# Mixture prologue: layer norm, transposes and router logits unrolled and software-pipelined, with the first weight splits moved behind the router's exponentials

A Trainium2 kernel in raw Bass, reviewed for correctness before it was run.

## The reference

~~~python
import numpy as np
import jax
import jax.numpy as jnp
def _softmax(x, axis=-1):
    return jax.nn.softmax(x, axis=axis)
def _gelu(x):
    return jax.nn.gelu(x, approximate=True)
def _silu(x):
    return jax.nn.silu(x)
def _sigmoid(x):
    return jax.nn.sigmoid(x)
def _layernorm(x, axis=-1, eps=1e-05):
    m = jnp.mean(x, axis=axis, keepdims=True)
    v = jnp.var(x, axis=axis, keepdims=True)
    return (x - m) / jnp.sqrt(v + eps)
def _scatter_add(tgt, idx, src, axis=0):
    return tgt.at[idx].add(src)
def _segment_sum(src, seg, n):
    return jax.ops.segment_sum(src, seg, n)
kernel_name = 'mk_decoder_preln_d1_seqx_r8_d22f24'
def setup_inputs(seed: int=0):
    np.random.seed(seed)
    _w = jnp.asarray
    def _rec_inputs():
        import jax
        import jax.numpy as jnp
        _rk = jax.random.key(seed)
        x = 7.22e-05 + 1 * jax.random.normal(jax.random.fold_in(_rk, 1), (16, 128, 256), jnp.float32)
        _lenS = 128 - jax.random.randint(jax.random.fold_in(_rk, 7), (16,), 0, max(1, 128 // 4) + 1, jnp.int32)
        _lenS2 = 128 - jax.random.randint(jax.random.fold_in(_rk, 8), (16,), 0, max(1, 128 // 4) + 1, jnp.int32)
        _ctx_1024P = jax.random.normal(jax.random.fold_in(_rk, 11), (16, 16, 128), jnp.float32)
        _ctx_1024c = jax.random.dirichlet(jax.random.fold_in(_rk, 511), 0.3 * jnp.ones((16,), jnp.float32), (16, 128))
        _ctx_1024t = jnp.einsum('bsk,bkd->bsd', _ctx_1024c, _ctx_1024P)
        _ctx_1024t = _ctx_1024t * jax.lax.rsqrt(jnp.mean(jnp.square(_ctx_1024t)) + 1e-12) * 0.953939
        ctx_1024 = -1.39393e-06 + 0.999914 * (_ctx_1024t + 0.3 * jax.random.normal(jax.random.fold_in(_rk, 611), (16, 128, 128), jnp.float32))
        fside_BxSx2_0 = jax.random.uniform(jax.random.fold_in(_rk, 12), (16, 128, 2), jnp.float32, 0.0, 0.999707)
        return (x, ctx_1024, fside_BxSx2_0)
    x, ctx_1024, fside_BxSx2_0 = _rec_inputs()
    def _L0_attn_setup():
        import jax, jax.numpy as jnp
        import numpy as np
        H = 16
        D_MODEL = 256
        HEAD_DIM = D_MODEL // H
        B, S = (4, 256)
        key = jax.random.key(seed)
        ks = jax.random.split(key, 9)
        std = D_MODEL ** (-0.5)
        hidden_states = jax.random.normal(ks[0], (B, S, D_MODEL), dtype=jnp.float32)
        q_w = jax.random.normal(ks[1], (H * HEAD_DIM, D_MODEL), dtype=jnp.float32) * std
        k_w = jax.random.normal(ks[2], (HEAD_DIM, D_MODEL), dtype=jnp.float32) * std
        v_w = jax.random.normal(ks[3], (HEAD_DIM, D_MODEL), dtype=jnp.float32) * std
        o_w = jax.random.normal(ks[4], (D_MODEL, H * HEAD_DIM), dtype=jnp.float32) * std
        q_b = jnp.zeros((H * HEAD_DIM,), dtype=jnp.float32)
        k_b = jnp.zeros((HEAD_DIM,), dtype=jnp.float32)
        v_b = jnp.zeros((HEAD_DIM,), dtype=jnp.float32)
        o_b = jnp.zeros((D_MODEL,), dtype=jnp.float32)
        return {'hidden_states': hidden_states, 'q_w': q_w, 'q_b': q_b, 'k_w': k_w, 'k_b': k_b, 'v_w': v_w, 'v_b': v_b, 'o_w': o_w, 'o_b': o_b}
    _L0_attn_all = _L0_attn_setup()
    _L0_attn_in = {k: v for k, v in _L0_attn_all.items() if k in ('q_w', 'q_b', 'k_w', 'k_b', 'v_w', 'v_b', 'o_w', 'o_b')}
    del _L0_attn_all
    def _L0_xattn_setup():
        import jax, jax.numpy as jnp
        import numpy as np
        DIM = 256
        CTX_DIM = 128
        N_HEADS = 32
        HEAD_DIM = DIM // N_HEADS
        POS_DIM = 2
        B, N, CTXN = (2, 256, 256)
        ROPE_BASE = 10000.0
        def apply_axial_rope(x, pos):
            b, n, h, d = x.shape
            p = pos.shape[-1]
            dpa = d // p
            half = dpa // 2
            freqs = ROPE_BASE ** (-jnp.arange(half, dtype=x.dtype) / half)
            ang = pos[..., :, None] * freqs
            cos = jnp.cos(ang)[:, :, None, :, :]
            sin = jnp.sin(ang)[:, :, None, :, :]
            xr = x.reshape(b, n, h, p, half, 2)
            x1, x2 = (xr[..., 0], xr[..., 1])
            out = jnp.stack([x1 * cos - x2 * sin, x1 * sin + x2 * cos], axis=-1)
            return out.reshape(b, n, h, d)
        key = jax.random.key(seed)
        ks = jax.random.split(key, 8)
        x = jax.random.normal(ks[0], (B, N, DIM), jnp.float32)
        ctx = jax.random.normal(ks[1], (B, CTXN, CTX_DIM), jnp.float32)
        pos_map = jax.random.uniform(ks[2], (B, N, POS_DIM), jnp.float32)
        ctx_pos_map = jax.random.uniform(ks[3], (B, CTXN, POS_DIM), jnp.float32)
        Wq = jax.random.normal(ks[4], (DIM, DIM), jnp.float32) / np.sqrt(DIM)
        Wkv = jax.random.normal(ks[5], (CTX_DIM, 2 * DIM), jnp.float32) / np.sqrt(CTX_DIM)
        Wout = jax.random.normal(ks[6], (DIM, DIM), jnp.float32) / np.sqrt(DIM)
        bout = jnp.zeros((DIM,), jnp.float32)
        return {'x': x, 'ctx': ctx, 'pos_map': pos_map, 'ctx_pos_map': ctx_pos_map, 'Wq': Wq, 'Wkv': Wkv, 'Wout': Wout, 'bout': bout}
    _L0_xattn_all = _L0_xattn_setup()
    _L0_xattn_in = {k: v for k, v in _L0_xattn_all.items() if k in ('Wq', 'Wkv', 'Wout', 'bout')}
    del _L0_xattn_all
    def _L0_ffn_setup():
        import jax, jax.numpy as jnp
        import numpy as np
        B, S, H = (2, 256, 256)
        E, K = (16, 4)
        I_MOE, I_SH = (176, 704)
        key = jax.random.key(seed)
        ks = jax.random.split(key, 9)
        def w(k, shape, fan_in):
            return jax.random.normal(k, shape, jnp.float32) * fan_in ** (-0.5)
        return {'hidden_states': jax.random.normal(ks[0], (B, S, H), jnp.float32), 'router_w': w(ks[1], (E, H), H), 'w_gate': w(ks[2], (E, H, I_MOE), H), 'w_up': w(ks[3], (E, H, I_MOE), H), 'w_down': w(ks[4], (E, I_MOE, H), I_MOE), 'sh_gate': w(ks[5], (H, I_SH), H), 'sh_up': w(ks[6], (H, I_SH), H), 'sh_down': w(ks[7], (I_SH, H), I_SH), 'sh_gate_w': w(ks[8], (H, 1), H)}
    _L0_ffn_all = _L0_ffn_setup()
    _L0_ffn_in = {k: v for k, v in _L0_ffn_all.items() if k in ('router_w', 'w_gate', 'w_up', 'w_down', 'sh_gate', 'sh_up', 'sh_down', 'sh_gate_w')}
    del _L0_ffn_all
    return {'x': x, 'ctx_1024': ctx_1024, 'fside_BxSx2_0': fside_BxSx2_0, 'L0_attn_q_w': _L0_attn_in['q_w'], 'L0_attn_q_b': _L0_attn_in['q_b'], 'L0_attn_k_w': _L0_attn_in['k_w'], 'L0_attn_k_b': _L0_attn_in['k_b'], 'L0_attn_v_w': _L0_attn_in['v_w'], 'L0_attn_v_b': _L0_attn_in['v_b'], 'L0_attn_o_w': _L0_attn_in['o_w'], 'L0_attn_o_b': _L0_attn_in['o_b'], 'L0_xattn_Wq': _L0_xattn_in['Wq'], 'L0_xattn_Wkv': _L0_xattn_in['Wkv'], 'L0_xattn_Wout': _L0_xattn_in['Wout'], 'L0_xattn_bout': _L0_xattn_in['bout'], 'L0_ffn_router_w': _L0_ffn_in['router_w'], 'L0_ffn_w_gate': _L0_ffn_in['w_gate'], 'L0_ffn_w_up': _L0_ffn_in['w_up'], 'L0_ffn_w_down': _L0_ffn_in['w_down'], 'L0_ffn_sh_gate': _L0_ffn_in['sh_gate'], 'L0_ffn_sh_up': _L0_ffn_in['sh_up'], 'L0_ffn_sh_down': _L0_ffn_in['sh_down'], 'L0_ffn_sh_gate_w': _L0_ffn_in['sh_gate_w']}
def reference(x, ctx_1024, fside_BxSx2_0, L0_attn_q_w, L0_attn_q_b, L0_attn_k_w, L0_attn_k_b, L0_attn_v_w, L0_attn_v_b, L0_attn_o_w, L0_attn_o_b, L0_xattn_Wq, L0_xattn_Wkv, L0_xattn_Wout, L0_xattn_bout, L0_ffn_router_w, L0_ffn_w_gate, L0_ffn_w_up, L0_ffn_w_down, L0_ffn_sh_gate, L0_ffn_sh_up, L0_ffn_sh_down, L0_ffn_sh_gate_w):
    import jax
    import jax.numpy as jnp
    def _L0_attn_ref(hidden_states, q_w, q_b, k_w, k_b, v_w, v_b, o_w, o_b):
        import jax, jax.numpy as jnp
        import numpy as np
        H = 16
        D_MODEL = 256
        HEAD_DIM = D_MODEL // H
        B, S = (4, 256)
        b, s, _ = hidden_states.shape
        q = (hidden_states @ q_w.T + q_b).reshape(b, s, H, HEAD_DIM)
        k = hidden_states @ k_w.T + k_b
        v = hidden_states @ v_w.T + v_b
        scores = jnp.einsum('bqhd,bkd->bhqk', q, k) / HEAD_DIM ** 0.5
        causal = jnp.triu(jnp.ones((s, s), dtype=bool), k=1)
        scores = jnp.where(causal[None, None], -jnp.inf, scores)
        attn = jax.nn.softmax(scores.astype(jnp.float32), axis=-1).astype(q.dtype)
        out = jnp.einsum('bhqk,bkd->bqhd', attn, v).reshape(b, s, H * HEAD_DIM)
        return out @ o_w.T + o_b
    def _L0_xattn_ref(x, ctx, pos_map, ctx_pos_map, Wq, Wkv, Wout, bout):
        import jax, jax.numpy as jnp
        import numpy as np
        DIM = 256
        CTX_DIM = 128
        N_HEADS = 32
        HEAD_DIM = DIM // N_HEADS
        POS_DIM = 2
        B, N, CTXN = (2, 256, 256)
        ROPE_BASE = 10000.0
        def apply_axial_rope(x, pos):
            b, n, h, d = x.shape
            p = pos.shape[-1]
            dpa = d // p
            half = dpa // 2
            freqs = ROPE_BASE ** (-jnp.arange(half, dtype=x.dtype) / half)
            ang = pos[..., :, None] * freqs
            cos = jnp.cos(ang)[:, :, None, :, :]
            sin = jnp.sin(ang)[:, :, None, :, :]
            xr = x.reshape(b, n, h, p, half, 2)
            x1, x2 = (xr[..., 0], xr[..., 1])
            out = jnp.stack([x1 * cos - x2 * sin, x1 * sin + x2 * cos], axis=-1)
            return out.reshape(b, n, h, d)
        b, n, _ = x.shape
        ctx_n = ctx.shape[1]
        q = (x @ Wq).reshape(b, n, N_HEADS, HEAD_DIM)
        k, v = jnp.split(ctx @ Wkv, 2, axis=-1)
        k = k.reshape(b, ctx_n, N_HEADS, HEAD_DIM)
        v = v.reshape(b, ctx_n, N_HEADS, HEAD_DIM)
        q = apply_axial_rope(q, pos_map)
        k = apply_axial_rope(k, ctx_pos_map)
        scale = 1.0 / np.sqrt(HEAD_DIM).astype(np.float32)
        logits = jnp.einsum('bqhd,bkhd->bhqk', q, k) * scale
        w = jax.nn.softmax(logits, axis=-1)
        attn = jnp.einsum('bhqk,bkhd->bqhd', w, v)
        attn = attn.reshape(b, n, N_HEADS * HEAD_DIM)
        return attn @ Wout + bout
    def _L0_ffn_ref(hidden_states, router_w, w_gate, w_up, w_down, sh_gate, sh_up, sh_down, sh_gate_w):
        import jax, jax.numpy as jnp
        import numpy as np
        B, S, H = (2, 256, 256)
        E, K = (16, 4)
        I_MOE, I_SH = (176, 704)
        orig = hidden_states.shape
        h = hidden_states.reshape(-1, orig[-1])
        N = h.shape[0]
        logits = h @ router_w.T
        probs = jax.nn.softmax(logits.astype(jnp.float32), axis=-1)
        top_vals, top_idx = jax.lax.top_k(probs, K)
        top_vals = top_vals / jnp.maximum(top_vals.sum(-1, keepdims=True), 1e-09)
        top_vals = top_vals.astype(h.dtype)
        comb = jnp.zeros((N, E), h.dtype).at[jnp.arange(N)[:, None], top_idx].add(top_vals)
        g = jnp.einsum('nh,ehi->eni', h, w_gate)
        u = jnp.einsum('nh,ehi->eni', h, w_up)
        y = jnp.einsum('eni,eih->enh', jax.nn.silu(g) * u, w_down)
        routed = jnp.einsum('enh,ne->nh', y, comb)
        shared = jax.nn.silu(h @ sh_gate) * (h @ sh_up) @ sh_down
        sg = jax.nn.sigmoid(h @ sh_gate_w)
        return (routed + sg * shared).reshape(orig)
    x = x + _L0_attn_ref(_layernorm(x, axis=-1), L0_attn_q_w, L0_attn_q_b, L0_attn_k_w, L0_attn_k_b, L0_attn_v_w, L0_attn_v_b, L0_attn_o_w, L0_attn_o_b)
    x = x + _L0_xattn_ref(_layernorm(x, axis=-1), ctx_1024, fside_BxSx2_0, fside_BxSx2_0, L0_xattn_Wq, L0_xattn_Wkv, L0_xattn_Wout, L0_xattn_bout)
    x = x + _L0_ffn_ref(_layernorm(x, axis=-1), L0_ffn_router_w, L0_ffn_w_gate, L0_ffn_w_up, L0_ffn_w_down, L0_ffn_sh_gate, L0_ffn_sh_up, L0_ffn_sh_down, L0_ffn_sh_gate_w)
    return x
_drawn_inputs = setup_inputs
def setup_inputs(seed=0):
    import zlib
    import numpy as np
    out = dict(_drawn_inputs(seed))
    spreads = {'L0_attn_q_b': (0.0, 0.1),
     'L0_attn_k_b': (0.0, 0.1),
     'L0_attn_v_b': (0.0, 0.1),
     'L0_attn_o_b': (0.0, 0.1),
     'L0_xattn_bout': (0.0, 0.1)}
    factors = {}
    for name, (base, spread) in spreads.items():
        noise = np.random.default_rng([zlib.crc32(name.encode()), seed]).standard_normal(out[name].shape)
        drawn = base * np.exp(spread * noise) if base else spread * noise
        out[name] = jnp.asarray(drawn.astype(out[name].dtype))
    for name, factor in factors.items():
        out[name] = (out[name] * factor).astype(out[name].dtype)
    return out
~~~

## The kernel before

This version passed the check below.

Parts that the change does not touch are left out, as marked.

~~~python
from contextlib import ExitStack
import concourse.bass as bass
from concourse import mybir
F32 = mybir.dt.float32
F32R = mybir.dt.float32r
BF16 = mybir.dt.bfloat16
ALU = mybir.AluOpType
ACT = mybir.ActivationFunctionType
AX = mybir.AxisListType
P = 128
NB = 16
D = 256
KC = D // P
UH = 16
HD_A = 16
HD_B = 8
NH_B = 32
CTX = 128
EPS = 1e-5
MASKED = -1e30
SLOTS = 4
MROW = 96
VW = 32
STACK_DMAS = 6
NE, TOPK, FE = 16, 4, 176
NSH = 4
FH = (NE + NSH) * FE
TOK = NB * P
TT = 512
NT = TOK // TT
CA, CB = 5, 6
CG = CA + CB
UG = CG * NT
NG = 2
NU = NG * UG + CB * NT
RAW = CB * P
LASTC = FH - (FH // P) * P
FREQ1 = 10000.0 ** -0.5
TWO_PI_HI = 6.28125
TWO_PI_LO = 2 * 3.141592653589793 - 6.28125
ROUND = 1.5 * 2 ** 23
PI_IN = 3.1415925
# ... lines 43 to 58 left out
def prepare(nc, io, g, tmp):
    def sb(name, shape, dt=F32):
        return tmp.enter_context(nc.sbuf_tensor(name, shape, dt))
    def sem(name):
        return tmp.enter_context(nc.semaphore(name))
# ... lines 64 to 226 left out
def self_attention(nc, g, tmp):
    def sb(name, shape, dt=F32):
        return tmp.enter_context(nc.sbuf_tensor(name, shape, dt))
    def sem(name):
        return tmp.enter_context(nc.semaphore(name))
# ... lines 232 to 260 left out
    AHEAD = 4
    def at(j, c):
        return 4 * j + c, c % SLOTS, j + c // SLOTS
    with nc.Block() as block:
# ... lines 265 to 362 left out
        def _(act):
            def step(j, c):
# ... lines 365 to 381 left out
                if valid(j, c + 1, NB):
                    b, s, _ = at(j, c + 1)
                    act.wait_ge(mT_done, b + 1)
                    if not (isinstance(b, int) and b < 2):
                        _, s_2, r_2 = at(j, c - 1)
                        act.wait_ge(mrow_in[s_2], 16 * (r_2 + 1))
                    nc.scalar.copy(mT[:, s % 2, :], acc[0:32, 384:512]).then_inc(mT_out, 1)
                exps(1)
                if valid(j, c + AHEAD, NB):
                    b, s, _ = at(j, c + AHEAD)
                    p = s % 2
                    act.wait_ge(trx_done, b + 1)
                    nc.scalar.copy(xnT[:, p].rearrange("p k t -> p (k t)"), mid[:, 0:D]).then_inc(xnT_done, 1)
                    act.wait_ge(proj_done, b + 1)
                    need(act, q_split, b - 1)
# ... lines 397 to 401 left out
                    nc.scalar.activation(kf[:, p, :], mid[0:96, 256:384], ACT.Identity, bias=g["qkb"][0:96, 2:3])
                    nc.scalar.copy(v[:, s, 0:HD_A], mid[:, 384:400]).then_inc(qkv_out, 1)
            steps(act, step, -AHEAD, 1, 2, NB)
        @block.tensor
        def _(pe):
            def step(j, c):
# ... lines 408 to 461 left out
                if pm:
# ... lines 463 to 466 left out
                    nc.tensor.matmul(acc[0:32, 384:512], mxs[:, (sl2 + 1) % 2].rearrange("p a h -> p (a h)"), g["nident"][:],
                                     start=True, stop=True).then_inc(mT_done, 1)
                shifted(1)
                if done:
# ... lines 471 to 475 left out
                if ahead:
                    pe.wait_ge(xn_done, b3 + 1)
                    need(pe, qkv_out, b3)
                    need(pe, x_added, b3 - AHEAD)
                    for k in range(KC):
                        last = nc.tensor.transpose(mid[:, P * k:P * k + P], xn[:, sl3 % 2, P * k:P * k + P], g["ident"][:])
                    last.then_inc(trx_done, 1)
                scores(3)
                values(1)
                if ahead:
# ... lines 486 to 492 left out
                    for k in range(KC):
                        nc.tensor.matmul(mid[:, 384:400], xnT[:, sl3 % 2, k, :], g["wvT"][:, k, :], start=(k == 0), stop=False)
                    nc.tensor.matmul(mid[:, 384:400], g["ones_row"][:], g["vb_row"][:], start=False, stop=True).then_inc(proj_done, 1)
            steps(pe, step, -AHEAD, 1, 2, NB)
def cross_attention(nc, io, g, tmp):
    def sb(name, shape, dt=F32):
        return tmp.enter_context(nc.sbuf_tensor(name, shape, dt))
    def sem(name):
        return tmp.enter_context(nc.semaphore(name))
    x, s1, s2, mid, acc = g["x"], g["s1"], g["s2"], g["mid"], g["acc"]
    NUNIT = 2 * NB
    QK = 4 * P
# ... lines 505 to 539 left out
    LN_AHEAD, PROJ_AHEAD, TURN_AHEAD, V_AHEAD = 7, 6, 5, 2
    FIRST, ENTER, LOOPED, LAST = -7, 5, 5, NUNIT + 1
    TERMS = 3
# ... lines 543 to 546 left out
    def has(j, c):
        return valid(j, c, NUNIT)
    def k_spread_half(eng, ops, j, c, u, done):
        if not has(j, c + 3):
            return
        b, s, r = at(j, c + 3)
        eng.wait_ge(k_in[s], 16 * TERMS * (r + 1))
        need(eng, s1_done, 4 * b - 4)
        ops.tensor_tensor(k_spread[:, s % 2, 8 * u:8 * u + 8, :].rearrange("p (n i) t -> p n i t", n=2),
                          kst[0:MROW, s, 2 * u:2 * u + 2, :].unsqueeze(2).broadcast_to([MROW, 2, 4, P]),
                          of_head[0:MROW].unsqueeze(1).unsqueeze(3).broadcast_to([MROW, 2, 4, P]), ALU.mult).then_inc(done, 1)
    with nc.Block() as block:
        @block.sync
# ... lines 560 to 588 left out
        def _(pool):
            nc.gpsimd.memset(v[:], 1.0).then_inc(init, 1)
            def step(j, c):
                if has(j, c + 1):
# ... lines 593 to 595 left out
                    nc.gpsimd.tensor_tensor(q_spread[0:MROW, s % 2, 8:16, :].rearrange("p (n i) t -> p n i t", n=2),
                                            qst[:, s, 2:4, :].unsqueeze(2).broadcast_to([MROW, 2, 4, P]),
                                            of_head[0:MROW].unsqueeze(1).unsqueeze(3).broadcast_to([MROW, 2, 4, P]), ALU.mult).then_inc(q_spread_p, 1)
                k_spread_half(pool, nc.gpsimd, j, c, 0, k_spread_p)
                if c % 2 == 0 and has(j, c + PROJ_AHEAD):
# ... lines 601 to 603 left out
                    nc.gpsimd.tensor_tensor(by_sin[:].rearrange("p (a t) -> p a t", a=4), swapped[:].rearrange("p (a t) -> p a t", a=4),
                                            g["rope"][:, 0, b, :].unsqueeze(1).broadcast_to([P, 4, P]), ALU.mult).then_inc(sin_done, 1)
                if c % 2 and has(j, c + TURN_AHEAD):
                    b, p = batch(j, c + TURN_AHEAD)
                    pool.wait_ge(qk_hi, b + 1)
                    nc.gpsimd.tensor_tensor(qklo[:, p].rearrange("p a b t -> p (a b t)"), by_cos[:],
                                            qkhi[:, p].rearrange("p a b t -> p (a b t)").bitcast(F32), ALU.subtract).then_inc(qk_lo, 1)
                if c % 2 and has(j, c + LN_AHEAD):
                    b, p = batch(j, c + LN_AHEAD)
                    pool.wait_ge(ln_aggr, b + 1)
                    nc.gpsimd.tensor_tensor(rstd[:, p, 0:1], mv[:, p, 1:2], g["ln_eps"][:, 0:1], ALU.add).then_inc(eps_done, 1)
                    pool.wait_ge(eps_done, b + 1)
                    nc.gpsimd.tensor_tensor(rstd[:, p, 1:2], rstd[:, p, 0:1], g["ln_pow"][:, 0:1], ALU.pow).then_inc(rstd_done, 1)
                    pool.wait_ge(xn_done, b + 1)
                    nc.gpsimd.tensor_tensor(x[:, b, :], x[:, b, :], g["ob"][:, 1, :], ALU.add).then_inc(ob_added, 1)
            steps(pool, step, FIRST, ENTER, LOOPED, LAST)
        @block.vector
        def _(dve):
            def step(j, c):
# ... lines 623 to 633 left out
                if not even and has(j, c + TURN_AHEAD):
                    b, _ = batch(j, c + TURN_AHEAD)
                    dve.wait_ge(sin_done, b + 1)
                    dve.wait_ge(qk_out, b + 1)
                    nc.vector.tensor_tensor(by_cos[:], by_cos[:], by_sin[:], ALU.add).then_inc(turned, 1)
                row_max(1)
                if done:
# ... lines 641 to 648 left out
                    nc.vector.tensor_tensor(o[:, par, P * half:P * half + P].rearrange("p (i g d) -> p i g d", i=4, g=4), pv[:, :, :, 0:HD_B],
                                            rcv.unsqueeze(3).broadcast_to([P, 4, 4, HD_B]), ALU.mult).then_inc(o_normed, 1)
                ln = not even and has(j, c + LN_AHEAD)
                b, p = batch(j, c + LN_AHEAD) if ln else (0, 0)
                if ln:
                    nc.vector.bn_stats(stats[:, p, :], x[:, b, :]).then_inc(ln_stats, 1)
                if ln:
                    dve.wait_ge(ln_stats, b + 1)
                row_max(2)
                if ln:
                    nc.vector.bn_aggr(mv[:, p, :], stats[:, p, :]).then_inc(ln_aggr, 1)
                row_max(3)
                if not even and has(j, c - 3) and has(j, c - 2):
                    b0, _ = batch(j, c - 3)
                    dve.wait_ge(out_done, b0 + 1)
                    dve.wait_ge(ob_added, b0 + 1)
                    nc.vector.tensor_tensor(x[:, b0, :], mid[:, 0:D], x[:, b0, :], ALU.add).then_inc(x_added, 1)
                if p1:
                    dve.wait_ge(max_done, 4 * b1 + 4)
                    need(dve, mT_done, b1 - 1)
                    nc.vector.tensor_copy(mxs[:, sl1 % 2, 0, :].bitcast(F32R), mx[:]).then_inc(mx_hi, 1)
                    dve.wait_ge(mx_hi, b1 + 1)
                    nc.vector.tensor_tensor(mxs[:, sl1 % 2, 1, :], mx[:], mxs[:, sl1 % 2, 0, :], ALU.subtract).then_inc(mx_split, 1)
                k_spread_half(dve, nc.vector, j, c, 1, k_spread_v)
                if ln:
                    dve.wait_ge(rstd_done, b + 1)
                    need(dve, trx_done, b - 1)
                    nc.vector.tensor_scalar(xn[:, p, :], x[:, b, :], mv[:, p, 0:1], rstd[:, p, 1:2],
                                            ALU.subtract, ALU.mult).then_inc(xn_done, 1)
                if even and has(j, c + PROJ_AHEAD):
                    b, p = batch(j, c + PROJ_AHEAD)
                    dve.wait_ge(qk_swapped, b + 1)
                    need(dve, qk_lo, b)
                    nc.vector.tensor_tensor(by_cos[:].rearrange("p (a t) -> p a t", a=4), mid[:].rearrange("p (a t) -> p a t", a=4),
                                            g["rope"][:, 1, b, :].unsqueeze(1).broadcast_to([P, 4, P]), ALU.mult).then_inc(qk_out, 1)
            steps(dve, step, FIRST, ENTER, LOOPED, LAST)
        @block.scalar
        def _(act):
            def step(j, c):
# ... lines 688 to 704 left out
                if has(j, c - 1):
                    b, s, _ = at(j, c - 1)
                    act.wait_ge(pv_done, 2 * b + 2)
                    need(act, tb_done, b)
                    nc.scalar.copy(sums[:], acc[:]).then_inc(sums_out, 1)
                exps(0)
                if even and has(j, c + V_AHEAD):
                    b, p = batch(j, c + V_AHEAD)
                    act.wait_ge(v_done, b + 1)
                    if isinstance(b, int) and b == 0:
                        act.wait_ge(init, 1)
                    nc.scalar.copy(v[:, p, :, 0:HD_B], mid[:, 0:D].rearrange("p (h d) -> p h d", h=NH_B)).then_inc(v_out, 1)
                if not even and has(j, c - 3) and has(j, c - 2):
                    b, p = batch(j, c - 3)
                    act.wait_ge(trO_done, b + 1)
                    nc.scalar.copy(oT[:, p].rearrange("p k t -> p (k t)"), mid[:, 0:D]).then_inc(oT_done, 1)
                if not even and has(j, c + TURN_AHEAD):
                    b, p = batch(j, c + TURN_AHEAD)
                    act.wait_ge(turned, b + 1)
                    if not (isinstance(b, int) and b < 2):
                        _, s_2, r_2 = at(j, c + 2)
                        act.wait_ge(q_in[s_2], 16 * TERMS * (r_2 + 1))
                        act.wait_ge(k_in[s_2], 16 * TERMS * (r_2 + 1))
                    nc.scalar.copy(qkhi[:, p].rearrange("p a b t -> p (a b t)"), by_cos[:]).then_inc(qk_hi, 1)
                if even and has(j, c + PROJ_AHEAD):
                    b, p = batch(j, c + PROJ_AHEAD)
                    act.wait_ge(trx_done, b + 1)
                    nc.scalar.copy(xcT[:, p].rearrange("p k t -> p (k t)"), mid[:, 0:3 * P]).then_inc(xcT_done, 1)
                if even:
                    spread_queries()
                if has(j, c + 1):
                    b, s, _ = at(j, c + 1)
                    act.wait_ge(mT_done, b + 1)
                    if not (isinstance(b, int) and b < 2):
                        _, s_2, r_2 = at(j, c - 1)
                        act.wait_ge(mrow_in[s_2], 16 * (r_2 + 1))
                    nc.scalar.copy(mT[:, s % 2, :], acc[0:32, 384:512]).then_inc(mT_out, 1)
                exps(1)
                if not even:
                    spread_queries()
                if even and has(j, c + PROJ_AHEAD):
# ... lines 746 to 748 left out
                    nc.scalar.copy(swapped[0:64, :], mid[64:P, :])
                    nc.scalar.copy(swapped[64:P, :], mid[0:64, :]).then_inc(qk_swapped, 1)
            steps(act, step, FIRST, ENTER, LOOPED, LAST)
        @block.tensor
        def _(pe):
            def step(j, c):
# ... lines 755 to 760 left out
                def scores(n):
# ... lines 762 to 769 left out
                    nc.tensor.matmul(s1[:, n % 2, :], qst[:, sl1, n, :], k_spread[:, sl1 % 2, 4 * n:4 * n + 4, :],
                                     start=True, stop=True).then_inc(s1_done, 1)
                def shifted(u):
                    if not p2:
# ... lines 774 to 804 left out
                if not odd and has(j, c + V_AHEAD):
                    b, p = batch(j, c + V_AHEAD)
                    need(pe, x_added, b - 2)
                    pe.wait_ge(qk_out, cap(b + 2, NB))
                    nc.tensor.matmul(mid[:, 0:D], xcT[:, p, KC, :], g["wkv"][:, D:2 * D], start=True, stop=True).then_inc(v_done, 1)
                shifted(0)
                scores(1)
# ... lines 812 to 817 left out
                if not odd and has(j, c + PROJ_AHEAD):
                    b, p = batch(j, c + PROJ_AHEAD)
                    pe.wait_ge(xn_done, b + 1)
                    need(pe, v_out, b - 1)
                    need(pe, qk_out, b)
                    pe.wait_ge(ctx_in[p], 16 * (j + (c + PROJ_AHEAD) // 4 + 1))
                    for k in range(KC):
                        nc.tensor.transpose(mid[:, P * k:P * k + P], xn[:, p, P * k:P * k + P], g["ident"][:])
                    nc.tensor.transpose(mid[:, 2 * P:3 * P], ctx[:, p, :], g["ident"][:]).then_inc(trx_done, 1)
                scores(2)
                if odd and has(j, c - 3) and has(j, c - 2):
# ... lines 829 to 836 left out
                if has(j, c + 1):
# ... lines 838 to 841 left out
                    nc.tensor.matmul(acc[0:32, 384:512], mxs[:, (sl2 + 1) % 2].rearrange("p a h -> p (a h)"), g["nident"][:],
                                     start=True, stop=True).then_inc(mT_done, 1)
                scores(3)
                if odd and has(j, c - 3) and has(j, c - 2):
# ... lines 846 to 873 left out
def mixture(nc, io, g, out, tmp):
    def sb(name, shape, dt=F32):
        return tmp.enter_context(nc.sbuf_tensor(name, shape, dt))
    def sem(name):
        return tmp.enter_context(nc.semaphore(name))
    x, ident, identb, s1, s2, last2 = g["x"], g["ident"], g["identb"], g["s1"], g["s2"], g["last2"]
    NSLOT = 2 * CB
# ... lines 881 to 889 left out
    logits_ps, yT = last2[:, 1, :], last2
    raw_in, sel_ok, w_hi, w_lo = sem("raw_in"), sem("sel_ok"), sem("w_hi"), sem("w_lo")
    (ln_stats, ln_aggr, eps_done, rstd_done, xn_done, trx_done, x_full, x_hi, x_lo, lgT_done, lgT_out, logit_done) = (sem("m_" + n) for n in (
        "ln_stats", "ln_aggr", "eps_done", "rstd_done", "xn_done", "trx_done", "x_full", "x_hi", "x_lo", "lgT_done", "lgT_out", "logit_done"))
    r_dve, r_exp, comb_trans, comb_out = sem("r_dve"), sem("r_exp"), sem("comb_trans"), sem("comb_out")
    (gate_done, up_done, silu_done, prod_done, h_done, h_hi, h_lo, down_done, y_added) = (sem("u_" + n) for n in (
        "gate_done", "up_done", "silu_done", "prod_done", "h_done", "h_hi", "h_lo", "down_done", "y_added"))
    y_zero, yt_done, x_final, stored = sem("y_zero"), sem("yt_done"), sem("x_final"), sem("stored")
    comb_ready, raw_tail = sem("comb_ready"), sem("raw_tail")
    GROUP_DMAS = 9
    FREE = 4
    BT = TT // P
    stats = sb("m_stats", [P, BT, 6])
    mv = sb("m_mv", [P, BT, 2])
    rstd = sb("m_rstd", [P, 2, BT])
    lg = sb("lg", [P, NB, NE])
    pr = sb("pr", [P, NB, NE + 4])
    rest = sb("rest", [P, NB, NE + 4])
    top = sb("top", [P, NB, 8])
    red = sb("red", [P, 4, NB])
    comb = sb("comb", [P, NB, NE + NSH])
    c3 = sb("c3", [P, NB, 96], BF16)
    sg = sb("silu_gate", [P, 2, TT])
    prod = sb("prod", [P, TT])
    h = sb("h_full", [P, 2, TT])
    xn = h[:].rearrange("p a (i d) -> p (a i) d", d=D)
    xf = sg
    lgT = prod
    hhi = sb("h_hi", [P, 4, TT], F32R)
    hlo = sb("h_lo", [P, 4, TT], F32R)
    def mix_steps(eng, step, last):
        for c in range(2):
            step(0, c)
# ... lines 923 to 937 left out
        if c >= 24 and c % 4 == 0 and c // 4 - 6 < CA:
            return c // 4 - 6, c // 4 - 6, P
        return None
    def split_count(j, c):
        if isinstance(j, int) and j == NG:
            return CG * NG + CB - 1
        return CG * j + (CA + c // 3 - 1 if c <= 18 else CG + c // 4 - 6)
    def raw_wait(eng, j, c):
        if isinstance(j, int) and j == NG:
            eng.wait_ge(raw_tail, 16)
        else:
            eng.wait_ge(raw_in, 16 * GROUP_DMAS * (2 * j + (2 if c <= 18 else 3)))
    def twice(eng, count, step):
        step(0)
        with eng.Fori(1, count) as j:
            step(j)
    with nc.Block() as block:
        @block.sync
        def _(sp):
            down = io["w_down"].rearrange("e i n -> (e i) n")
            def columns(e, n, lo, first, width):
                for w, name in enumerate(("w_gate", "w_up")):
                    for k in range(KC):
                        sp.dma_start(raw_gu[:, w, k, lo:lo + n * width].rearrange("p (e i) -> p e i", e=n),
                                     io[name][e:e + n, P * k:P * k + P, first:first + width].rearrange("e p i -> p e i")).then_inc(raw_in, 16)
            for j in range(NG):
                need(sp, w_lo, CG * j)
                cut = CA * P - 3 * FE
                columns(8 * j, 3, 0, 0, FE)
                columns(8 * j + 3, 1, 3 * FE, 0, cut)
                row = CG * P * j
                sp.dma_start(raw_d[:, 0:CA, :], down[row:row + CA * P, :].rearrange("(c p) n -> p c n", p=P)).then_inc(raw_in, 16)
                sp.wait_ge(w_lo, CG * j + CA)
                columns(8 * j + 3, 1, 0, cut, FE - cut)
                columns(8 * j + 4, 4, FE - cut, 0, FE)
                row += CA * P
                sp.dma_start(raw_d[:, 0:CB, :], down[row:row + CB * P, :].rearrange("(c p) n -> p c n", p=P)).then_inc(raw_in, 16)
            sp.wait_ge(w_lo, CG * NG)
            for w, name in enumerate(("sh_gate", "sh_up")):
                for k in range(KC):
                    for half in range(2):
                        cols = slice(2 * FE * half, 2 * FE * (half + 1))
                        sp.dma_start(raw_gu[:, w, k, cols], io[name][P * k:P * k + P, cols]).then_inc(raw_in, 16)
            sp.dma_start(raw_d[:, 0:CA, :], io["sh_down"][0:CA * P, :].rearrange("(c p) n -> p c n", p=P)).then_inc(raw_in, 16)
            sp.dma_start(raw_d[0:LASTC, CA, :], io["sh_down"][CA * P:NSH * FE, :]).then_inc(raw_tail, 16)
            for n in range(4):
                sp.wait_ge(x_final, 4 * n + 4)
                sp.dma_start(out[4 * n:4 * n + 4].rearrange("b p d -> p b d"), x[:, 4 * n:4 * n + 4, :]).then_inc(stored, 16)
            sp.wait_ge(stored, 64)
        @block.gpsimd
        def _(pool):
            def split_lo(slot, raw, rows, n):
                pool.wait_ge(w_hi, n + 1)
                nc.gpsimd.tensor_tensor(wgu[:, slot, :, :, 1, 0:rows].rearrange("p w k n -> p (w k) n"),
                                        raw_gu[:, :, :, P * raw:P * raw + rows].rearrange("p w k n -> p (w k) n"),
                                        wgu[:, slot, :, :, 0, 0:rows].rearrange("p w k n -> p (w k) n").bitcast(F32), ALU.subtract)
                nc.gpsimd.tensor_tensor(wd[0:rows, slot, 1, :], raw_d[0:rows, raw, :],
                                        wd[0:rows, slot, 0, :].bitcast(F32), ALU.subtract).then_inc(w_lo, 1)
            def deviation(n):
                pool.wait_ge(ln_aggr, BT * n + BT)
                need(pool, xn_done, n)
                nc.gpsimd.tensor_tensor(rstd[:, 0, :], mv[:, :, 1], g["ln_eps"][:, 0:1].broadcast_to([P, BT]), ALU.add).then_inc(eps_done, 1)
                pool.wait_ge(eps_done, n + 1)
                nc.gpsimd.tensor_tensor(rstd[:, 1, :], rstd[:, 0, :], g["ln_pow"][:, 0:1].broadcast_to([P, BT]), ALU.pow).then_inc(rstd_done, 1)
            twice(pool, NB // BT, deviation)
            nc.gpsimd.memset(c3[:], 0.0).then_inc(y_zero, 1)
            nc.gpsimd.memset(sel[:], 1.0).then_inc(sel_ok, 1)
            pool.wait_ge(sel_ok, 1)
            nc.gpsimd.affine_select(out=sel[0:32], in_=sel[0:32], compare_op=ALU.is_ge, fill=0.0, base=0,
                                    pattern=[[1, FH]], channel_multiplier=-FE).then_inc(sel_ok, 1)
            pool.wait_ge(sel_ok, 2)
            nc.gpsimd.affine_select(out=sel[0:32], in_=sel[0:32], compare_op=ALU.is_ge, fill=0.0, base=FE - 1,
                                    pattern=[[-1, FH]], channel_multiplier=FE).then_inc(sel_ok, 1)
            nc.gpsimd.memset(y[:, 0], 0.0).then_inc(down_done, FREE)
            nc.gpsimd.memset(y[:, 1], 0.0).then_inc(y_added, 1)
            for q in range(CA):
                split_lo(q, q, P, q)
            def step(j, c):
                u = UG * j + c
                if exists(j, c):
# ... lines 1018 to 1020 left out
                    nc.gpsimd.tensor_tensor(hlo[0:rows, c % 4, :], h[0:rows, c % 2, :], hhi[0:rows, c % 4, :].bitcast(F32),
                                            ALU.subtract).then_inc(h_lo, 1)
                at = split_at(j, c)
                if at:
                    split_lo(*at, split_count(j, c))
            mix_steps(pool, step, NU - 1)
        @block.scalar
        def _(act):
            def split_hi(slot, raw, rows, n):
                nc.scalar.copy(wgu[:, slot, :, :, 0, 0:rows].rearrange("p w k n -> p (w k) n"),
                               raw_gu[:, :, :, P * raw:P * raw + rows].rearrange("p w k n -> p (w k) n"))
                nc.scalar.copy(wd[0:rows, slot, 0, :], raw_d[0:rows, raw, :]).then_inc(w_hi, 1)
            act.wait_ge(raw_in, 16 * GROUP_DMAS)
            def full_and_hi(n):
                need(act, lgT_done, n)
                need(act, x_lo, n)
                for a in range(2):
                    act.wait_ge(trx_done, 2 * n + a + 1)
                    nc.scalar.copy(xf[:, :, 2 * P * a:2 * P * a + 2 * P].rearrange("p k (i t) -> p i k t", i=2),
                                   s1[:, a, :].rearrange("p (i k t) -> p i k t", i=2, k=KC)).then_inc(x_full, 1)
                    nc.scalar.copy(xhi[:, :, bass.ds(TT * n + 2 * P * a, 2 * P)].rearrange("p k (i t) -> p i k t", i=2),
                                   s1[:, a, :].rearrange("p (i k t) -> p i k t", i=2, k=KC)).then_inc(x_hi, 1)
                act.wait_ge(lgT_done, n + 1)
                need(act, logit_done, n)
                nc.scalar.copy(lgT[0:NE + 1, :], s2[0:NE + 1, 0, 0, :]).then_inc(lgT_out, 1)
            twice(act, NB // BT, full_and_hi)
            for q in range(CA):
                split_hi(q, q, P, q)
            act.wait_ge(r_dve, 2)
            nc.scalar.activation(pr[:, :, 0:NE], lg[:], ACT.Exp).then_inc(r_exp, 1)
            nc.scalar.activation(comb[:, :, NE], logits_ps[:, 0:NB * (NE + 1)].rearrange("p (b e) -> p b e", b=NB)[:, :, NE],
                                 ACT.Exp, scale=-1.0).then_inc(r_exp, 1)
            for n in range(4):
                act.wait_ge(comb_trans, n + 1)
                nc.scalar.copy(combT[:, TT * n:TT * n + TT], s2[0:96, n % 2, 1, 0:TT // 2].bitcast(BF16)).then_inc(comb_out, 1)
            def step(j, c):
                u = UG * j + c
                if exists(j, c):
                    rows = unit(j, c)[5]
                    act.wait_ge(gate_done, u + 1)
                    need(act, prod_done, u - 1)
                    nc.scalar.activation(sg[0:rows, c % 2, :], s1[0:rows, c % 2, :], ACT.Silu).then_inc(silu_done, 1)
                jb, cb = back(j, c, 1)
                if exists(jb, cb):
                    rows = unit(jb, cb)[5]
                    act.wait_ge(h_done, u)
                    act.wait_ge(down_done, u - 4 + FREE)
                    nc.scalar.copy(hhi[0:rows, cb % 4, :], h[0:rows, cb % 2, :]).then_inc(h_hi, 1)
                at = split_at(j, c)
                if at:
                    raw_wait(act, j, c)
                    act.wait_ge(down_done, FREE + UG * j + (0 if c <= 18 else CA * NT))
                    split_hi(*at, None)
            mix_steps(act, step, NU)
        @block.vector
        def _(dve):
            nc.vector.memset(pr[:, :, NE:NE + 4], -1.0).then_inc(r_dve, 1)
            def lo_parts(n):
                dve.wait_ge(x_hi, 2 * n + 2)
                nc.vector.tensor_tensor(xlo[:, :, bass.ds(TT * n, TT)], xf[:], xhi[:, :, bass.ds(TT * n, TT)].bitcast(F32),
                                        ALU.subtract).then_inc(x_lo, 1)
            def normalised(n):
                need(dve, ln_aggr, BT * n)
                for i in range(BT):
                    nc.vector.bn_stats(stats[:, i, :], x[:, BT * n + i, :]).then_inc(ln_stats, 1)
                dve.wait_ge(ln_stats, BT * n + BT)
                need(dve, xn_done, n)
                if not isinstance(n, int):
                    lo_parts(n - 1)
                for i in range(BT):
                    nc.vector.bn_aggr(mv[:, i, :], stats[:, i, :]).then_inc(ln_aggr, 1)
                dve.wait_ge(rstd_done, n + 1)
                need(dve, trx_done, 2 * n)
                for i in range(BT):
                    last = nc.vector.tensor_scalar(xn[:, i, :], x[:, BT * n + i, :], mv[:, i, 0:1], rstd[:, 1, i:i + 1],
                                                   ALU.subtract, ALU.mult)
                last.then_inc(xn_done, 1)
            twice(dve, NB // BT, normalised)
            lo_parts(NB // BT - 1)
            dve.wait_ge(sel_ok, 3)
            nc.vector.tensor_copy(sel[32:64], sel[0:32]).then_inc(sel_ok, 1)
            nc.vector.tensor_copy(sel[64:96], sel[0:32]).then_inc(sel_ok, 1)
            made = [1]
            def then(ins, *more):
                made[0] += 1
                ins.then_inc(r_dve, 1)
                dve.wait_ge(r_dve, made[0])
            lps = logits_ps[:, 0:NB * (NE + 1)].rearrange("p (b e) -> p b e", b=NB)[:, :, 0:NE]
            wide = lambda a: a.unsqueeze(2).broadcast_to([P, NB, NE])
            dve.wait_ge(logit_done, NB // BT)
            nc.vector.tensor_reduce(red[:, 0, :], lps, AX.X, ALU.max).then_inc(ln_stats, 1)
            dve.wait_ge(ln_stats, NB + 1)
            then(nc.vector.tensor_tensor(lg[:], lps, wide(red[:, 0, :]), ALU.subtract))
            dve.wait_ge(r_exp, 1)
            then(nc.vector.tensor_reduce(red[:, 1, :], pr[:, :, 0:NE], AX.X, ALU.add))
            then(nc.vector.reciprocal(red[:, 1, :], red[:, 1, :]))
            then(nc.vector.tensor_tensor(pr[:, :, 0:NE], pr[:, :, 0:NE], wide(red[:, 1, :]), ALU.mult))
            for b in range(NB):
                last = nc.vector.max(out=top[:, b, :], in_=pr[:, b, 0:NE])
            then(last)
            then(nc.vector.memset(top[:, :, TOPK:8], -1.0))
            for b in range(NB):
# ... lines 1123 to 1141 left out
            def step(j, c):
                u = UG * j + c
                if exists(j, c):
# ... lines 1145 to 1147 left out
                    dve.wait_ge(up_done, u + 1)
                    nc.vector.tensor_tensor(prod[0:rows, :], s2[0:rows, c % 2, 0, :], sg[0:rows, c % 2, :], ALU.mult).then_inc(prod_done, 1)
                    dve.wait_ge(prod_done, u + 1)
                    need(dve, h_lo, u - 1)
                    nc.vector.tensor_tensor(h[0:rows, c % 2, :], s2[0:rows, c % 2, 1, :], prod[0:rows, :], ALU.mult).then_inc(h_done, 1)
                jb, cb = back(j, c, 2)
                if exists(jb, cb) and unit(jb, cb)[7]:
                    gj, gc, t = unit(jb, cb)[0:3]
                    dve.wait_ge(down_done, UG * jb + cb + 1 + FREE)
                    nc.vector.tensor_tensor(y[:, :, TT * t:TT * t + TT], last2[:], y[:, :, TT * t:TT * t + TT], ALU.add).then_inc(y_added, 1)
            mix_steps(dve, step, NU + 1)
            for b in range(NB):
                dve.wait_ge(yt_done, b + 1)
                nc.vector.tensor_tensor(x[:, b, :], s1[:, b % 2, 0:D], x[:, b, :], ALU.add).then_inc(x_final, 1)
        def tiles(j, c):
            if isinstance(j, int) and j == NG:
                return 2 * NT * NG + c // CB
            return 2 * NT * j + (c // CA if c < CA * NT else NT + (c - CA * NT) // CB)
        @block.tensor
        def _(pe):
            def transposed_and_routed(n):
                pe.wait_ge(xn_done, n + 1)
                need(pe, x_hi, 2 * n)
                for a in range(2):
                    for i in range(2):
                        for k in range(KC):
                            last = nc.tensor.transpose(s1[:, a, D * i + P * k:D * i + P * k + P], xn[:, 2 * a + i, P * k:P * k + P], ident[:])
                    last.then_inc(trx_done, 1)
                pe.wait_ge(x_full, 2 * n + 2)
                need(pe, lgT_out, n)
                for k in range(KC):
                    last = nc.tensor.matmul(s2[0:NE + 1, 0, 0, :], g["wr"][:, k, :], xf[:, k, :], start=(k == 0), stop=(k == KC - 1))
                last.then_inc(lgT_done, 1)
                pe.wait_ge(lgT_out, n + 1)
                for i in range(BT):
                    last = nc.tensor.matmul(logits_ps[:, bass.ds((NE + 1) * (BT * n + i), NE + 1)], lgT[0:NE + 1, P * i:P * i + P],
                                            ident[0:NE + 1, 0:NE + 1], start=True, stop=True)
                last.then_inc(logit_done, 1)
            twice(pe, NB // BT, transposed_and_routed)
            def comb_transposes():
                pe.wait_ge(comb_ready, 1)
                for n in range(4):
                    need(pe, comb_out, n - 1)
                    for q in range(4):
                        last = nc.tensor.transpose(s2[0:96, n % 2, 1, 0:TT // 2].bitcast(BF16)[:, P * q:P * q + P], c3[:, 4 * n + q, :], identb[:])
                    last.then_inc(comb_trans, 1)
                pe.wait_ge(sel_ok, 5)
                pe.wait_ge(comb_out, 4)
            pe.wait_ge(x_lo, NB // BT)
            pe.wait_ge(x_hi, NB // 2)
            def three(ps, w_hi_ap, w_lo_ap, m_hi, m_lo, start, stop):
                nc.tensor.matmul(ps, w_hi_ap, m_hi, start=start, stop=False)
                nc.tensor.matmul(ps, w_hi_ap, m_lo, start=False, stop=False)
                return nc.tensor.matmul(ps, w_lo_ap, m_hi, start=False, stop=stop)
            def step(j, c):
                u = UG * j + c
                if exists(j, c):
                    gj, gc, t, slot, chunk, rows, first, last_of = unit(j, c)
                    pe.wait_ge(w_lo, chunk + 1)
                    toks = slice(TT * t, TT * t + TT)
                    need(pe, silu_done, u - 1)
# ... lines 1209 to 1218 left out
                    need(pe, h_done, u - 1)
                    nc.tensor.matmul(s2[0:rows, c % 2, 1, :], sel[:, bass.ds(P * chunk, rows)], combT[:, toks], start=True, stop=True).then_inc(up_done, 1)
                jb, cb = back(j, c, 2)
                if exists(jb, cb):
# ... lines 1223 to 1239 left out
def build(nc, io, out):
    with ExitStack() as ctx:
        def sb(name, shape, dt=F32):
            return ctx.enter_context(nc.sbuf_tensor(name, shape, dt))
        g = {
# ... lines 1245 to 1248 left out
            "s1": ctx.enter_context(nc.psum_tensor("s1", [P, 2, 512], F32)),
            "s2": ctx.enter_context(nc.psum_tensor("s2", [P, 2, 2, 512], F32)),
            "x_in": ctx.enter_context(nc.semaphore("x_in")),
        }
        last2 = ctx.enter_context(nc.psum_tensor("last2", [P, 2, 512], F32))
        g["last2"], g["mid"], g["acc"] = last2, last2[:, 0, :], last2[:, 1, :]
        with ExitStack() as att:
            def sa(name, shape, dt=F32):
                return att.enter_context(nc.sbuf_tensor(name, shape, dt))
# ... lines 1258 to 1275 left out
_INS = [("x", "x"), ("ctx", "ctx_1024"), ("pos", "fside_BxSx2_0"), ("q_w", "L0_attn_q_w"), ("q_b", "L0_attn_q_b"),
# ... lines 1277 to 1282 left out
def kernel(**inputs):
# ... lines 1284 to 1289 left out
    for short, name in _INS:
        a = _np.ascontiguousarray(inputs[name])
        arrays[f"in_{short}"] = a
        io[short] = nc.dram_tensor(f"in_{short}", a.shape, _mybir.dt.from_np(a.dtype), kind="ExternalInput").ap()
    out = nc.dram_tensor("out_0", inputs["x"].shape, _mybir.dt.float32, kind="ExternalOutput").ap()
# ... lines 1295 to 1298 left out
~~~

## The change

The four rounds of layer norm, transposition and routing at the start of the mixture stage leave their hardware loops and become straight-line code. Statistics get a column per token block, so the Vector engine can take the moments of round n+1 before it normalises round n. The Tensor engine issues the next round's transposes before this round's logits, and the logits are turned back with PE transposes instead of identity matmuls. The Scalar engine splits only the first weight chunk before the router's exponentials and the other four after them.

~~~diff
--- before.py
+++ after.py
@@ -898,11 +898,12 @@
     comb_ready, raw_tail = sem("comb_ready"), sem("raw_tail")
     GROUP_DMAS = 9
     FREE = 4
     BT = TT // P
-    stats = sb("m_stats", [P, BT, 6])
-    mv = sb("m_mv", [P, BT, 2])
-    rstd = sb("m_rstd", [P, 2, BT])
+    NR = NB // BT
+    stats = sb("m_stats", [P, NB, 6])
+    mv = sb("m_mv", [P, NB, 2])
+    rstd = sb("m_rstd", [P, 2, NB])
     lg = sb("lg", [P, NB, NE])
     pr = sb("pr", [P, NB, NE + 4])
     rest = sb("rest", [P, NB, NE + 4])
     top = sb("top", [P, NB, 8])
@@ -946,12 +947,8 @@
         if isinstance(j, int) and j == NG:
             eng.wait_ge(raw_tail, 16)
         else:
             eng.wait_ge(raw_in, 16 * GROUP_DMAS * (2 * j + (2 if c <= 18 else 3)))
-    def twice(eng, count, step):
-        step(0)
-        with eng.Fori(1, count) as j:
-            step(j)
     with nc.Block() as block:
         @block.sync
         def _(sp):
             down = io["w_down"].rearrange("e i n -> (e i) n")
@@ -992,15 +989,14 @@
                                         raw_gu[:, :, :, P * raw:P * raw + rows].rearrange("p w k n -> p (w k) n"),
                                         wgu[:, slot, :, :, 0, 0:rows].rearrange("p w k n -> p (w k) n").bitcast(F32), ALU.subtract)
                 nc.gpsimd.tensor_tensor(wd[0:rows, slot, 1, :], raw_d[0:rows, raw, :],
                                         wd[0:rows, slot, 0, :].bitcast(F32), ALU.subtract).then_inc(w_lo, 1)
-            def deviation(n):
+            for n in range(NR):
+                four = slice(BT * n, BT * n + BT)
                 pool.wait_ge(ln_aggr, BT * n + BT)
-                need(pool, xn_done, n)
-                nc.gpsimd.tensor_tensor(rstd[:, 0, :], mv[:, :, 1], g["ln_eps"][:, 0:1].broadcast_to([P, BT]), ALU.add).then_inc(eps_done, 1)
+                nc.gpsimd.tensor_tensor(rstd[:, 0, four], mv[:, four, 1], g["ln_eps"][:, 0:1].broadcast_to([P, BT]), ALU.add).then_inc(eps_done, 1)
                 pool.wait_ge(eps_done, n + 1)
-                nc.gpsimd.tensor_tensor(rstd[:, 1, :], rstd[:, 0, :], g["ln_pow"][:, 0:1].broadcast_to([P, BT]), ALU.pow).then_inc(rstd_done, 1)
-            twice(pool, NB // BT, deviation)
+                nc.gpsimd.tensor_tensor(rstd[:, 1, four], rstd[:, 0, four], g["ln_pow"][:, 0:1].broadcast_to([P, BT]), ALU.pow).then_inc(rstd_done, 1)
             nc.gpsimd.memset(c3[:], 0.0).then_inc(y_zero, 1)
             nc.gpsimd.memset(sel[:], 1.0).then_inc(sel_ok, 1)
             pool.wait_ge(sel_ok, 1)
             nc.gpsimd.affine_select(out=sel[0:32], in_=sel[0:32], compare_op=ALU.is_ge, fill=0.0, base=0,
@@ -1029,28 +1025,30 @@
             def split_hi(slot, raw, rows, n):
                 nc.scalar.copy(wgu[:, slot, :, :, 0, 0:rows].rearrange("p w k n -> p (w k) n"),
                                raw_gu[:, :, :, P * raw:P * raw + rows].rearrange("p w k n -> p (w k) n"))
                 nc.scalar.copy(wd[0:rows, slot, 0, :], raw_d[0:rows, raw, :]).then_inc(w_hi, 1)
-            act.wait_ge(raw_in, 16 * GROUP_DMAS)
-            def full_and_hi(n):
-                need(act, lgT_done, n)
-                need(act, x_lo, n)
-                for a in range(2):
-                    act.wait_ge(trx_done, 2 * n + a + 1)
-                    nc.scalar.copy(xf[:, :, 2 * P * a:2 * P * a + 2 * P].rearrange("p k (i t) -> p i k t", i=2),
-                                   s1[:, a, :].rearrange("p (i k t) -> p i k t", i=2, k=KC)).then_inc(x_full, 1)
-                    nc.scalar.copy(xhi[:, :, bass.ds(TT * n + 2 * P * a, 2 * P)].rearrange("p k (i t) -> p i k t", i=2),
-                                   s1[:, a, :].rearrange("p (i k t) -> p i k t", i=2, k=KC)).then_inc(x_hi, 1)
+            def logits_out(n):
                 act.wait_ge(lgT_done, n + 1)
                 need(act, logit_done, n)
                 nc.scalar.copy(lgT[0:NE + 1, :], s2[0:NE + 1, 0, 0, :]).then_inc(lgT_out, 1)
-            twice(act, NB // BT, full_and_hi)
-            for q in range(CA):
-                split_hi(q, q, P, q)
+            for n in range(NR):
+                if n:
+                    act.wait_ge(lgT_done, n)
+                    act.wait_ge(x_lo, n)
+                for a in range(2):
+                    act.wait_ge(trx_done, 2 * n + a + 1)
+                    src = s1[:, a, :].rearrange("p (i k t) -> p i k t", i=2, k=KC)
+                    nc.scalar.copy(xf[:, :, 2 * P * a:2 * P * a + 2 * P].rearrange("p k (i t) -> p i k t", i=2), src).then_inc(x_full, 1)
+                    nc.scalar.copy(xhi[:, :, TT * n + 2 * P * a:TT * n + 2 * P * a + 2 * P].rearrange("p k (i t) -> p i k t", i=2), src).then_inc(x_hi, 1)
+                logits_out(n)
+            act.wait_ge(raw_in, 16 * GROUP_DMAS)
+            split_hi(0, 0, P, 0)
             act.wait_ge(r_dve, 2)
             nc.scalar.activation(pr[:, :, 0:NE], lg[:], ACT.Exp).then_inc(r_exp, 1)
             nc.scalar.activation(comb[:, :, NE], logits_ps[:, 0:NB * (NE + 1)].rearrange("p (b e) -> p b e", b=NB)[:, :, NE],
                                  ACT.Exp, scale=-1.0).then_inc(r_exp, 1)
+            for q in range(1, CA):
+                split_hi(q, q, P, q)
             for n in range(4):
                 act.wait_ge(comb_trans, n + 1)
                 nc.scalar.copy(combT[:, TT * n:TT * n + TT], s2[0:96, n % 2, 1, 0:TT // 2].bitcast(BF16)).then_inc(comb_out, 1)
             def step(j, c):
@@ -1074,30 +1072,33 @@
             mix_steps(act, step, NU)
         @block.vector
         def _(dve):
             nc.vector.memset(pr[:, :, NE:NE + 4], -1.0).then_inc(r_dve, 1)
-            def lo_parts(n):
-                dve.wait_ge(x_hi, 2 * n + 2)
-                nc.vector.tensor_tensor(xlo[:, :, bass.ds(TT * n, TT)], xf[:], xhi[:, :, bass.ds(TT * n, TT)].bitcast(F32),
-                                        ALU.subtract).then_inc(x_lo, 1)
+            def moments(n):
+                for b in range(BT * n, BT * n + BT):
+                    nc.vector.bn_stats(stats[:, b, :], x[:, b, :]).then_inc(ln_stats, 1)
+                dve.wait_ge(ln_stats, BT * n + BT)
+                for b in range(BT * n, BT * n + BT):
+                    nc.vector.bn_aggr(mv[:, b, :], stats[:, b, :]).then_inc(ln_aggr, 1)
             def normalised(n):
-                need(dve, ln_aggr, BT * n)
-                for i in range(BT):
-                    nc.vector.bn_stats(stats[:, i, :], x[:, BT * n + i, :]).then_inc(ln_stats, 1)
-                dve.wait_ge(ln_stats, BT * n + BT)
-                need(dve, xn_done, n)
-                if not isinstance(n, int):
-                    lo_parts(n - 1)
-                for i in range(BT):
-                    nc.vector.bn_aggr(mv[:, i, :], stats[:, i, :]).then_inc(ln_aggr, 1)
                 dve.wait_ge(rstd_done, n + 1)
                 need(dve, trx_done, 2 * n)
                 for i in range(BT):
-                    last = nc.vector.tensor_scalar(xn[:, i, :], x[:, BT * n + i, :], mv[:, i, 0:1], rstd[:, 1, i:i + 1],
-                                                   ALU.subtract, ALU.mult)
+                    b = BT * n + i
+                    last = nc.vector.tensor_scalar(xn[:, i, :], x[:, b, :], mv[:, b, 0:1], rstd[:, 1, b:b + 1], ALU.subtract, ALU.mult)
                 last.then_inc(xn_done, 1)
-            twice(dve, NB // BT, normalised)
-            lo_parts(NB // BT - 1)
+            def lo_parts(n):
+                dve.wait_ge(x_hi, 2 * n + 2)
+                nc.vector.tensor_tensor(xlo[:, :, TT * n:TT * n + TT], xf[:], xhi[:, :, TT * n:TT * n + TT].bitcast(F32),
+                                        ALU.subtract).then_inc(x_lo, 1)
+            moments(0)
+            for n in range(NR):
+                if n + 1 < NR:
+                    moments(n + 1)
+                normalised(n)
+                if n:
+                    lo_parts(n - 1)
+            lo_parts(NR - 1)
             dve.wait_ge(sel_ok, 3)
             nc.vector.tensor_copy(sel[32:64], sel[0:32]).then_inc(sel_ok, 1)
             nc.vector.tensor_copy(sel[64:96], sel[0:32]).then_inc(sel_ok, 1)
             made = [1]
@@ -1106,9 +1107,9 @@
                 ins.then_inc(r_dve, 1)
                 dve.wait_ge(r_dve, made[0])
             lps = logits_ps[:, 0:NB * (NE + 1)].rearrange("p (b e) -> p b e", b=NB)[:, :, 0:NE]
             wide = lambda a: a.unsqueeze(2).broadcast_to([P, NB, NE])
-            dve.wait_ge(logit_done, NB // BT)
+            dve.wait_ge(logit_done, NR)
             nc.vector.tensor_reduce(red[:, 0, :], lps, AX.X, ALU.max).then_inc(ln_stats, 1)
             dve.wait_ge(ln_stats, NB + 1)
             then(nc.vector.tensor_tensor(lg[:], lps, wide(red[:, 0, :]), ALU.subtract))
             dve.wait_ge(r_exp, 1)
@@ -1164,27 +1165,29 @@
                 return 2 * NT * NG + c // CB
             return 2 * NT * j + (c // CA if c < CA * NT else NT + (c - CA * NT) // CB)
         @block.tensor
         def _(pe):
-            def transposed_and_routed(n):
+            def transposes(n):
                 pe.wait_ge(xn_done, n + 1)
                 need(pe, x_hi, 2 * n)
                 for a in range(2):
                     for i in range(2):
                         for k in range(KC):
                             last = nc.tensor.transpose(s1[:, a, D * i + P * k:D * i + P * k + P], xn[:, 2 * a + i, P * k:P * k + P], ident[:])
                     last.then_inc(trx_done, 1)
+            transposes(0)
+            for n in range(NR):
                 pe.wait_ge(x_full, 2 * n + 2)
-                need(pe, lgT_out, n)
                 for k in range(KC):
                     last = nc.tensor.matmul(s2[0:NE + 1, 0, 0, :], g["wr"][:, k, :], xf[:, k, :], start=(k == 0), stop=(k == KC - 1))
                 last.then_inc(lgT_done, 1)
+                if n + 1 < NR:
+                    transposes(n + 1)
                 pe.wait_ge(lgT_out, n + 1)
                 for i in range(BT):
-                    last = nc.tensor.matmul(logits_ps[:, bass.ds((NE + 1) * (BT * n + i), NE + 1)], lgT[0:NE + 1, P * i:P * i + P],
-                                            ident[0:NE + 1, 0:NE + 1], start=True, stop=True)
+                    col = (NE + 1) * (BT * n + i)
+                    last = nc.tensor.transpose(logits_ps[:, col:col + NE + 1], lgT[0:NE + 1, P * i:P * i + P], ident[0:NE + 1, 0:NE + 1])
                 last.then_inc(logit_done, 1)
-            twice(pe, NB // BT, transposed_and_routed)
             def comb_transposes():
                 pe.wait_ge(comb_ready, 1)
                 for n in range(4):
                     need(pe, comb_out, n - 1)
@@ -1192,9 +1195,9 @@
                         last = nc.tensor.transpose(s2[0:96, n % 2, 1, 0:TT // 2].bitcast(BF16)[:, P * q:P * q + P], c3[:, 4 * n + q, :], identb[:])
                     last.then_inc(comb_trans, 1)
                 pe.wait_ge(sel_ok, 5)
                 pe.wait_ge(comb_out, 4)
-            pe.wait_ge(x_lo, NB // BT)
+            pe.wait_ge(x_lo, NR)
             pe.wait_ge(x_hi, NB // 2)
             def three(ps, w_hi_ap, w_lo_ap, m_hi, m_lo, start, stop):
                 nc.tensor.matmul(ps, w_hi_ap, m_hi, start=start, stop=False)
                 nc.tensor.matmul(ps, w_hi_ap, m_lo, start=False, stop=False)
~~~

## The check

The check is the build for the chip, then a run in the instruction-level simulator with its race detector on. The run must end, and the outputs must be finite and agree with the reference within bounds. The ways it can end:

A. it passes
B. a data race: two accesses to the same memory (SBUF, PSUM or DRAM) that nothing orders, a PSUM bank conflict among them
C. a semaphore race: a wait that different increments can meet, or an increment or clear that is not ordered with a wait and can change what the wait sees
D. deadlock or hang: instructions wait on each other for ever, whether the build finds the cycle, the simulator stops, or the run times out
E. NaN or inf turns up in an output or on the way
F. wrong values: finite, but they differ from the reference by more than the check allows
G. a read of memory that was never written or still holds another tile's data, or an access out of bounds
H. the build refuses the kernel: no space, an operand or instruction that the hardware rules do not allow, or a check of the builder such as low-precision accumulation
I. the chip stops the program with an error

## The review, before the run

Constants: NB=16, BT=4, NR=4, and two `trx_done`, `x_full` and `x_hi` increments per round.

**Order across engines (deadlock).**
- The Vector engine runs M0, M1, N0, M2, N1, L0, M3, N2, L1, N3, L2, L3 (moments, normalised, lo_parts).
- The Tensor engine runs T0, then for each n: router matmul, T(n+1), logits(n).
- N1 needs `trx_done` 2, which T0 gives. T1 needs `xn_done` 2 and `x_hi` 2. L0 follows N1.
- ACT round 1 needs `lgT_done` 1 and `x_lo` 1, then `trx_done` 3 and 4 from T1. Nothing in T1 waits on ACT round 1.
- Logits(0) needs `lgT_out` 1, which ACT gives before round 1. ACT's `logits_out(1)` needs `logit_done` 1, issued before router matmul 1.
- Rounds 2 and 3 repeat this: N3 waits for `trx_done` 6 from T2, L2 for `x_hi` 6, ACT round 3 for `x_lo` 3. There is no cycle.

**Buffers used again.**
- `s1`: T(n+1) waits for `x_hi` 2(n+1), after both ACT copies of both halves. While ACT reads half 0, PE writes half 1, which is another bank.
- `xf`: ACT rewrites it after `act.wait_ge(lgT_done, n)` and `act.wait_ge(x_lo, n)`, which cover both readers.
- `s2[0:NE + 1, 0, 0, :]`: the dropped `need(pe, lgT_out, n)` is covered by `pe.wait_ge(lgT_out, n + 1)` in the preceding trip.
- `lgT`: ACT still has `need(act, logit_done, n)`.
- `xn`: `need(dve, trx_done, 2 * n)` protects the only copy.
- `stats`, `mv`, `rstd`: each block has its own column, so dropping the `xn_done` waits in Pool and Vector loses nothing. Pool reads `mv[:, four, 1]` after `ln_aggr` 4n+4. Vector's own read of `mv` is ordered through `rstd_done`.
- Aliases `sg`/`xf`, `prod`/`lgT` and `h`/`xn`: PE waits for `x_lo` 4 and `x_hi` 8 before the units, and Vector waits for `logit_done` 4.

**Semaphore counts.**
- `ln_stats` reaches 16, and the reduce makes it 17 for `NB + 1`.
- `ln_aggr` and `rstd_done` may now run ahead of their waiters. Each has one in-order producer, as `x_final` and `w_lo` already do.
- `x_hi` totals 8, `x_lo` 4 and `logit_done` 4.

**Moved weight splits.**
- `split_hi(0)` still follows `raw_in` 144 (9 DMAs). SP's next group waits for `w_lo` 5, so nothing else can meet that wait.
- Pool's `split_lo(1)` now waits until ACT passes `r_dve` 2. That needs `sel_ok` 3 and four logits, and Pool issues its `sel` work before any `split_lo`.
- ACT finishes splits 1 to 4 before waiting on `comb_trans`, and they depend on none of the later work.

**Transpose in place of matmul.**
- `in_` is [17,128], the identity [17,17] and the output [128,17], all fp32. These are the shapes of the old matmul.
- The PSUM page of the Trainium skill limits the paired-slot hazard to 1- and 2-byte elements, so 17 fp32 columns at odd word offsets are fine.
- Sixteen writes share a bank, and each may clear the written bits. The data stays and nothing accumulates. The `s1` transposes already share banks in this way.
- Values pass through unchanged, so numerics do not get worse.

**Bank sharing.** ACT reads `logits_ps` only after `r_dve` 2, when Vector has finished with that bank.

**Space.** The three statistics tensors grow from 160 to 640 bytes per partition. The visible shapes and inferred hidden ones come to about 201 KiB against roughly 208 usable, so this fits.

**Names.** All four visible calls of `twice` are gone along with its definition. A call in an omitted line would fail the build, but none is likely, since the closing Vector loop is plain Python.

Least trust: the logits transpose with its 17-row operand. Next is the reordered ACT prologue against omitted lines.

Chances: A 89%, B 3%, C 1%, D 2%, E 0.5%, F 1%, G 0.5%, H 2.5%, I 0.5%.

Forecast: A

## The result

The version passed the check.

## Why

The run decides the verdict: the build, the simulator with its race detector and the value comparison all passed. The printed lines account for the risky places.

**Statistics ahead of use.** `moments(n + 1)` now stands before `normalised(n)` on the Vector engine. That is safe because `stats`, `mv` and `rstd` have a column per token block: `[P, NB, 6]`, `[P, NB, 2]` and `[P, 2, NB]`. Had `mv` kept four columns, the second round's `bn_aggr` would have overwritten means that the first `normalised` still had to read. The new widths are also what let Pool drop `need(pool, xn_done, n)`. With a four-column `rstd`, its second round could overwrite values that the Vector engine had yet to use.

**The cross-engine ring.** The Vector engine runs M0, M1, N0, M2, N1, L0, M3, N2, L1, N3, L2, L3 (moments, normalised, low parts).
- N3 waits for `trx_done` 6, which the third round of transposes gives.
- That round needs `x_hi` 4, which ACT gives in its second round, behind `act.wait_ge(x_lo, n)` with n = 1.
- L0 supplies that count, and it stands before N3.

Had L0 and L1 been placed after N3, the Vector engine would have waited in N3 for transposes that depend on L0 further down its own stream, and all three engines would have stopped.

**`xf`.** ACT overwrites it each round. Its two readers are the router matmul and `lo_parts`. `act.wait_ge(lgT_done, n)` covers the first and `act.wait_ge(x_lo, n)` the second. Without the second wait, ACT could write under the Vector engine's subtraction.

**`s1` and the logits bank of `s2`.** The next transposes wait for `x_hi` 2(n+1), after both ACT copies of both halves. The dropped `need(pe, lgT_out, n)` is covered by `pe.wait_ge(lgT_out, n + 1)` in the preceding trip. That wait precedes the next router matmul in the Tensor engine's own stream; the next round's transposes are issued before the wait and write `s1`, not this bank.

**Weight splits.** The first wait on `raw_in` is for 16 × 9 = 144. SP's visible calls issue 4 + 4 + 1 = 9 DMAs and then stop at `sp.wait_ge(w_lo, CG * j + CA)`, so no other DMA can meet that wait. Pool's second `split_lo` now waits until ACT has passed `r_dve` 2. Pool's part in reaching that count, the reciprocal deviations and the `sel` work, is issued earlier in its own stream.

**Logits.** Sixteen transposes fill 16 × 17 = 272 fp32 columns, 1088 bytes of one 2 KiB bank. Each writes its own columns and none accumulates. The Trainium skill's PSUM page limits the paired-slot behaviour of PE transposes to 1- and 2-byte elements.

The evidence does not settle whether the new order is faster (not run), nor how much SBUF is left beyond the fact that the build accepted it. The bodies of `need` and `unit` and the place where `comb_transposes` is called are among the lines left out.

## On a chip

The pass does not show how fp32 transposes of 17 partitions, started at 68-byte steps in one PSUM bank, behave on silicon; the PSUM page of the Trainium skill reports misplaced transpose writes only for 1- and 2-byte elements. It also says that the chip does not arbitrate two engines in one bank and quadrant and that a run in which they collide completes with an error status, so the semaphore order in the code has to hold at real timings (not run).

## The review in hindsight

The forecast of A was right. The deciding step was writing out the Vector engine's real sequence, "M0, M1, N0, M2, N1, L0, M3, N2, L1, N3, L2, L3", and setting it against the waits of the Tensor engine and ACT trip by trip. That showed each low part standing ahead of the wait that depends on it.

The second useful step was to take removed waits and name what replaced them: wider statistics for the `xn_done` waits, and the preceding trip's `lgT_out` wait for the one on `s2`. The review did not name the dropped `need(dve, ln_aggr, BT * n)`, which kept `bn_stats` from overwriting `stats` too early; the wider `stats` replaces that one too.

The figure of about 201 KiB of SBUF leans on shapes in omitted lines. The growth of 480 bytes per partition is exact, but the total could not be checked from what is printed; the build settled that it fits. The place given least trust, the 17-row transpose, was a fair choice, since it stands in place of an identity matmul.

## What to carry to other kernels

When a loop is unrolled and the next round's work is moved ahead of this round's, give every buffer that crosses the new overlap its own columns (in PSUM, where two engines may meet, its own bank), or keep the wait that protected it if that wait can still be met in the new order. For each wait that is removed, name the remaining line that orders the same two accesses, or the new columns that keep them apart. Then write each engine's sequence with trip numbers and follow the cross-engine waits back to their increments, and on through the waits in front of those increments, checking that none stands later in the waiter's own stream.
